# Two-layer decoder with attention, mixture of experts and ternary feed-forward

A Trainium2 kernel in raw Bass, and a series of changes to it. Each change is traced through the code, then its result is given.

The kernel runs two tile streams, `pre` (two narrow attention stages) and `post` (wide attention, narrow attention and a ternary feed-forward), with a mixture of eight experts between them. Each engine has its own program, and semaphores, many of them wrapped by `Mark`, order the engines against each other. The expert part goes through steps `EARLY` to `LAST - 1`: PE projects gates and ups and later the downs, ACT applies `Silu` and copies, and DVE multiplies, subtracts ACT's high-part copies to make the low parts and accumulates into `XR`. Expert weights are transposed through PSUM banks 6 and 7. The ternary weights in `FCW` are quantized on DVE, transposed by `fct` through the same two banks and copied into `FCT`, which the `post` stream reads.

## The inputs

The reference program's inputs, by name, type and shape:

~~~text
x: float32 [16, 64, 128]
ctx_1024: float32 [16, 64, 128]
mask_Bx1x1xS2_ik0: int32 [16, 1, 1, 64]
L0_attn_wq: float32 [128, 128]
L0_attn_bq: float32 [128]
L0_attn_wk: float32 [128, 128]
L0_attn_bk: float32 [128]
L0_attn_wv: float32 [128, 128]
L0_attn_bv: float32 [128]
L0_attn_wp: float32 [128, 128]
L0_attn_bp: float32 [128]
L0_xattn_Wq: float32 [128, 128]
L0_xattn_bq: float32 [128]
L0_xattn_Wk: float32 [128, 128]
L0_xattn_bk: float32 [128]
L0_xattn_Wv: float32 [128, 128]
L0_xattn_bv: float32 [128]
L0_xattn_Wo: float32 [128, 128]
L0_xattn_bo: float32 [128]
L0_ffn_gate_w: float32 [8, 128]
L0_ffn_wg: float32 [8, 512, 128]
L0_ffn_wu: float32 [8, 512, 128]
L0_ffn_wd: float32 [8, 128, 512]
L1_attn_W_qkv: float32 [128, 3072]
L1_attn_W_out: float32 [1024, 128]
L1_xattn_Wq: float32 [128, 128]
L1_xattn_Wk: float32 [128, 128]
L1_xattn_Wv: float32 [128, 128]
L1_xattn_Wo: float32 [128, 128]
L1_ffn_W_fc: float32 [512, 128]
L1_ffn_ln_w: float32 [512]
L1_ffn_ln_b: float32 [512]
L1_ffn_W_proj: float32 [128, 512]
~~~

## The kernel

This version passes the check below. Parts that the changes do not touch are left out, as marked.

~~~python
from contextlib import ExitStack
import numpy as np
import concourse.bass as bass
from concourse import mybir
F32 = mybir.dt.float32
BF16 = mybir.dt.bfloat16
F32R = mybir.dt.float32r
I32 = mybir.dt.int32
U32 = mybir.dt.uint32
ALU = mybir.AluOpType
ACT = mybir.ActivationFunctionType
AX = mybir.AxisListType
P = 128
BATCH, SEQ = 16, 64
NT = BATCH * SEQ // P
HEADS = 16
DH = 8
DW = 64
PAIRS = HEADS // 2
EXPERTS, INNER = 8, 512
CH = INNER // P
BANK = 512
LN_EPS = 1e-5
C_ID, C_COS, C_SIN, C_HEAD, C_CAUSAL, C_IOTA, C_FILL0, C_FILL1, C_ONES, C_HALF, C_END = (
    0, 128, 192, 256, 264, 328, 336, 464, 592, 720, 722)
CAUSAL_FILL = -(2.0 ** 100)
# ... lines 27 to 53 left out
def decoder_kernel(nc, A, out):
    with ExitStack() as ctx:
        def sb(name, shape, dt=F32):
            return ctx.enter_context(nc.sbuf_tensor(name, shape, dt))
        def sem(name):
            return ctx.enter_context(nc.semaphore(name))
        running = {}
        class Mark:
            def __init__(self, name, total=0):
                if name not in running:
                    running[name] = [sem(name), 0]
                self.sem, self.base = running[name]
                running[name][1] += total
            def at(self, n):
                return self.sem, self.base + n
        def bc(ap, axis, n):
            shape = list(ap.shape)
            shape.insert(axis, n)
            return ap.unsqueeze(axis).to_broadcast(shape)
        table = nc.inline_tensor(constants(), "shape_constants").ap()
        PS = ctx.enter_context(nc.psum_tensor("banks", [P, 8, BANK], F32))
        B_S, B_PT, B_Y, B_OX, B_K, B_Q = 0, 2, 4, 5, 6, 7
        cst = sb("cst", [P, C_END])
        X = sb("X", [P, NT, P])
        XR = sb("XR", [P, NT, P])
        XT = sb("XT", [P, NT * P])
        CT = sb("CT", [P, NT * P])
        WT = sb("WT", [P, 12, P])
        PR = sb("PR", [P, 2, HEADS * SEQ])
        PT = sb("PT", [P, 2, PAIRS, P])
        WQKV = sb("WQKV", [P, 3 * HEADS * DW])
        WOUT = sb("WOUT", [P, PAIRS, P])
        FCW = sb("FCW", [P, 2, CH, P])
        FCT = sb("FCT", [P, 2, CH, P])
# ... lines 88 to 98 left out
        QS = sb("QS", [P, 3, 2, P])
        TMP = sb("TMP", [P, 2, 4, SEQ])
        TC = sb("TC", [P, 2, 4, SEQ])
        TS = sb("TS", [P, 2, 4, SEQ])
        KT = sb("KT", [P, 2, 2, SEQ])
        KB = sb("KB", [P, 2, 2, 8, SEQ])
        VB = sb("VB", [P, 3, PAIRS, 2, 2, DH + 1])
# ... lines 106 to 109 left out
        R = sb("R", [P, 2, P])
# ... lines 111 to 124 left out
        pk = sb("pk", [P, 4, NT])
        comb = sb("comb", [P, 2, NT, EXPERTS])
        gam = sb("gam", [P, 8])
        U = sb("U", [P, 10240])
        XS = sb("XS", [P, 2, NT * P], F32R)
        WS = sb("WS", [P, 2, 3, 2, BANK], F32R)
        HS = sb("HS", [P, 2, 2, CH, BANK], F32R)
        ident = cst[:, C_ID:C_ID + P]
        def region(start, size, pattern=None, **k):
            v = U[:, start:start + size]
            return v.rearrange(pattern, **k) if pattern else v
        RAWW = region(0, 1536, "p (w f) -> p w f", w=12)
        CTXR = region(1536, 1024, "p (t f) -> p t f", t=NT)
        mki = region(2560, 512).bitcast(I32).rearrange("p (t k) -> p t k", t=NT)
        mri = U[0:6, 3072:3584].bitcast(I32).rearrange("p (t k) -> p t k", t=NT)
        RAW = region(4096, 6144, "p (n w i) -> p n w i", n=4, w=3)
        SG = PR[:, 0, :].rearrange("p (k t) -> p k t", k=2)
        HF = PR[:, 1, :].rearrange("p (k t) -> p k t", k=2)
        YE = PT[:, 1].rearrange("p r q -> p (r q)")[:, 0:BANK]
        FA = PT[:, 0].rearrange("p (n c) q -> p n (c q)", n=2)
        QK = region(0, 4096, "p (n c u t) -> p n c u t", n=2, c=2, u=PAIRS)
        VW = region(4096, 6144, "p (n b u a d) -> p n b u a d", n=3, b=2, u=PAIRS, a=2)
        YW = [XR, WT[:, 0:PAIRS, :]]
        FH = region(0, 1024, "p (n i) -> p n i", n=2)
        FN = region(1024, 1024, "p (n i) -> p n i", n=2)
        FT = region(2048, 1024, "p (n c t) -> p n c t", n=2, c=CH)
# ... lines 151 to 169 left out
        WNAMES = ["L0_attn_wq", "L0_attn_wk", "L0_attn_wv", "L0_attn_wp",
# ... lines 171 to 173 left out
        class Transposes:
            def __init__(self, name, groups, banks):
                self.groups, self.banks = groups, banks
                self.mm, self.copied = sem(name + "_transposed"), [sem(name + "_copied_act"), sem(name + "_copied_dve")]
            def pe(self, pe, some=None):
                for g in some or range(len(self.groups)):
                    waits, blocks, _ = self.groups[g]
                    for s, v in waits:
                        pe.wait_ge(s, v)
                    last = g - len(self.banks)
                    if last >= 0:
                        pe.wait_ge(self.copied[last % 2], last // 2 + 1)
                    bank = self.banks[g % len(self.banks)]
                    for n, (src, k) in enumerate(blocks):
                        m = pe.transpose(PS[:, bank, n * P:n * P + k], src, ident[0:k, 0:k])
                    m.then_inc(self.mm, 1)
            def copies(self, eng, part, some=None):
                for g in some or range(len(self.groups)):
                    if g % 2 != part:
                        continue
                    _, blocks, dst = self.groups[g]
                    eng.wait_ge(self.mm, g + 1)
                    src = PS[:, self.banks[g % len(self.banks)], 0:sum(k for _, k in blocks)]
                    if part == 0:
                        eng.activation(dst, src, ACT.Copy).then_inc(self.copied[0], 1)
                    else:
                        eng.tensor_copy(dst, src).then_inc(self.copied[1], 1)
            def done(self, eng, n=None):
                n = len(self.groups) if n is None else n
                eng.wait_ge(self.copied[0], (n + 1) // 2)
                if n > 1:
                    eng.wait_ge(self.copied[1], n // 2)
        def x_group(g):
            return ([(s_cst, 16), (s_x, 16)], [(X[:, 4 * g + j, :], P) for j in range(4)], XT[:, BANK * g:BANK * (g + 1)])
        def w_group(g):
            return ([(s_w, 16 * 9)] if g else [(s_w0, 16 * 4)], [(RAWW[:, 4 * g + j, :], P) for j in range(4)],
                    WT[:, 4 * g:4 * g + 4, :].rearrange("p w f -> p (w f)"))
        def c_group(g):
            return ([(s_ctx, 16)], [(CTXR[:, 4 * g + j, :], P) for j in range(4)], CT[:, BANK * g:BANK * (g + 1)])
        first = Transposes("first", [x_group(0), w_group(0), x_group(1)], [0, 1, 2])
        later = Transposes("later", [c_group(0), c_group(1), w_group(1), w_group(2),
                                      ([], [(gw[:, :], 8)], gwT[:, :])], [2, 3, 5])
        fct = Transposes("ternary", [([(s_tern, 1 + n)], [(FCW[:, n, c, :], P) for c in range(CH)],
                                      FCT[:, n, :, :].rearrange("p c f -> p (c f)")) for n in range(2)], [6, 7])
        class Norm:
            def __init__(self, name):
                self.r = Mark("residual_summed", 0 if name == "experts" else NT)
                self.st = Mark("stats_made", NT)
                self.mv = Mark("variance_made", NT)
                self.ve = Mark("eps_added", NT)
                self.rstd = Mark("rstd_made", NT)
                self.ln = Mark("normed", NT)
                self.xmm = Mark("x_transposed", NT)
                self.xev = Mark("xT_copied", NT)
                self.xr = Mark("bias_added", NT)
            def stats(self, dve, i, src):
                dve.bn_stats(stats[:, i % 2, :], src).then_inc(self.st.sem, 1)
                dve.wait_ge(*self.st.at(i + 1))
                dve.bn_aggr(mv[:, i % 2, :], stats[:, i % 2, :]).then_inc(self.mv.sem, 1)
            def rsqrt(self, pool, i):
# ... lines 234 to 236 left out
                pool.tensor_tensor(rstd[:, i % 2, :], ve[:, i % 2, :], half[:, :], ALU.pow).then_inc(self.rstd.sem, 1)
            def apply(self, dve, i, src):
                dve.wait_ge(*self.rstd.at(i + 1))
                dve.tensor_scalar(X[:, i, :], src, mv[:, i % 2, 0:1], rstd[:, i % 2, :],
                                  ALU.subtract, ALU.mult).then_inc(self.ln.sem, 1)
                dve.wait_ge(*self.ln.at(i + 1))
        class Stage:
            def none(self, eng, job):
                pass
# ... lines 246 to 250 left out
            def qkw_copies(self, eng, part, job):
                pass
# ... lines 253 to 263 left out
            def x_act(self, act, job):
                i = job.i
                act.wait_ge(*self.norm.xmm.at(i + 1))
                act.activation(XT[:, i * P:(i + 1) * P], PS[:, B_OX, 2 * P:3 * P], ACT.Copy).then_inc(self.norm.xev.sem, 1)
# ... lines 268 to 277 left out
            def ln_dve(self, dve, job):
                self.norm.apply(dve, job.i, R[:, job.i % 2, :])
            def rsqrt_pool(self, pool, job):
                self.norm.rsqrt(pool, job.i)
            def max_dve(self, dve, job):
                i, n = job.i, job.n
                dve.wait_ge(*self.s_mm.at(i + 1))
                s = PS[:, B_S:B_S + 2, :].rearrange("q g (h k) -> q (g h) k", k=SEQ)
                dve.tensor_reduce(mx[:, n % 2, :], s, AX.X, ALU.max).then_inc(self.max.sem, 1)
                dve.wait_ge(*self.max.at(i + 1))
                if job.ago(2):
                    dve.wait_ge(*job.ago(2).p_used())
# ... lines 290 to 297 left out
            def exp_act(self, act, job):
                act.wait_ge(*self.sub.at(job.i + 1))
                p = PR[:, job.n % 2, :]
                act.activation(p, p, ACT.Exp, scale=self.scale).then_inc(self.exp.sem, 1)
# ... lines 302 to 318 left out
            def p_used(self, i):
                return self.t_mm.at(2 * i + 2)
            def pt_read(self, i, m):
                return self.pt.at(2 * i + m + 1)
            def s_read(self, i):
                return self.sub.at(i + 1)
        class Narrow(Stage):
            def __init__(self, name, w, src, rope=False, bias=None, fill=None, row=None, next_row=None):
                self.w, self.src, self.rope, self.bias, self.fill = w, src, rope, bias, fill
                self.row, self.next_row, self.scale = row, next_row, float(DH) ** -0.5
                r = NT if rope else 0
                self.k_mm, self.q_mm, self.v_mm = Mark("k_projected", NT), Mark("q_projected", NT), Mark("v_projected", NT)
                self.tmpk, self.tmpq, self.cosd, self.shuf, self.sind = (
                    Mark("k_copied", r), Mark("q_copied", r), Mark("times_cos", r), Mark("pairs_swapped", r), Mark("times_sin", r))
                self.k_ready, self.q_ready, self.v_ready = Mark("k_ready", NT), Mark("q_ready", NT), Mark("v_ready", NT)
                self.kb, self.s_mm = Mark("k_blocks_made", 2 * NT), Mark("scored", NT)
                self.max, self.sub, self.exp = Mark("row_max_made", NT), Mark("max_subtracted", NT), Mark("exponentials_made", NT)
                self.t_mm, self.pt, self.pv = Mark("p_transposed", 2 * NT), Mark("pT_copied", 2 * NT), Mark("v_weighed", NT)
                self.rec, self.yn, self.y_mm = Mark("reciprocals_made", NT), Mark("y_normalized", NT), Mark("y_transposed", NT)
                self.yt, self.o_mm = Mark("yT_copied", NT), Mark("y_projected", NT)
                self.norm = Norm(name)
            def pt_used(self, i):
                return self.pv.at(i + 1)
            def y_read(self, i):
                return self.yn.at(i + 1)
            def qk_read(self, i):
                return [(self.tmpk if self.rope else self.k_ready).at(i + 1), (self.tmpq if self.rope else self.q_ready).at(i + 1)]
# ... lines 346 to 404 left out
            def v_read(self, i):
                return [self.v_ready.at(i + 1)]
# ... lines 407 to 414 left out
            def o_pe(self, pe, job):
                pe.wait_ge(*self.yt.at(job.i + 1))
                pe.matmul(PS[:, B_OX, P:2 * P], yT[:, job.n % 2, :], WT[:, self.w + 3, :],
                          start=True, stop=True).then_inc(self.o_mm.sem, 1)
# ... lines 419 to 506 left out
            def kt_used(self, i):
                return self.kb.at(2 * i + 2)
# ... lines 509 to 532 left out
            def kb_used(self, i):
                return self.s_mm.at(i + 1)
# ... lines 535 to 550 left out
        class Wide(Stage):
            wide = True
            def __init__(self, name):
                self.scale, self.row = float(DW) ** -0.5, None
                self.f_mm, self.f_act, self.f_dve = Mark("wide_projected"), Mark("wide_copied_act"), Mark("wide_copied_dve")
                self.s_mm = Mark("scored", NT)
                self.max, self.sub, self.exp = Mark("row_max_made", NT), Mark("max_subtracted", NT), Mark("exponentials_made", NT)
                self.sum, self.rec, self.pn = Mark("wide_summed", NT), Mark("reciprocals_made", NT), Mark("wide_p_normalized", NT)
                self.t_mm, self.pt, self.pv = Mark("p_transposed", 2 * NT), Mark("pT_copied", 2 * NT), Mark("v_weighed", 2 * NT)
                self.yt, self.o_mm = Mark("yT_copied", 2 * NT), Mark("y_projected", NT)
                self.norm = Norm(name)
            def pt_used(self, i):
                return self.pv.at(2 * i + 2)
            def y_read(self, i):
                return self.yt.at(2 * i + 2)
            def kt_used(self, i):
                return self.s_mm.at(i + 1)
            kb_used = kt_used
            def v_read(self, i):
                return self.fills_read(self.v_fill(i) + 1)
            def fills_read(self, f):
                return [self.f_act.at(f // 2 + 1), self.f_dve.at((f + 1) // 2)]
            def qk_read(self, i):
                return self.fills_read(self.qk_fill(i) + 3)
            def qk_fill(self, i):
                return 6 * i - 2 if i else 0
            def v_fill(self, i):
                return 6 * i + 8 if i < NT - 1 else 6 * NT - 2
# ... lines 579 to 640 left out
            def va_pe(self, pe, job):
                self.weigh(pe, job, 0)
            def vb_pe(self, pe, job):
                self.weigh(pe, job, 1)
# ... lines 645 to 655 left out
            def copy(self, eng, part, o, s):
                return eng.activation(o, s, ACT.Copy) if part == 0 else eng.tensor_copy(o, s)
# ... lines 658 to 684 left out
            def yb_act(self, act, job):
                self.ya_act(act, job, 1)
# ... lines 687 to 700 left out
        class Ternary(Stage):
            def __init__(self, name):
                self.row = None
                self.abs, self.gsum, self.thr, self.low = (
                    Mark("magnitudes_summed"), Mark("magnitude_totals_made"), Mark("thresholds_made"), Mark("negatives_found"))
                self.h_mm, self.gelu, self.st, self.mv = (
                    Mark("hidden_projected"), Mark("gelu_made"), Mark("hidden_stats_made"), Mark("hidden_variance_made"))
                self.ve, self.rstd, self.n = Mark("hidden_eps_added"), Mark("hidden_rstd_made"), Mark("hidden_normed")
                self.t_mm, self.ht, self.o_mm = Mark("hidden_transposed"), Mark("hiddenT_copied"), Mark("ternary_projected")
                self.norm = Norm(name)
            def s_read(self, i):
                return self.gelu.at(i + 1)
            def magnitudes(self, dve):
                dve.wait_ge(s_fc, 64)
                for n in range(2):
                    dve.tensor_reduce(gam[:, n:n + 1], FCW[:, n].rearrange("p c f -> p (c f)"), AX.X, ALU.add,
                                      apply_absolute_value=True).then_inc(self.abs.sem, 1)
            def totals(self, pe, bank_read):
                pe.wait_ge(*bank_read)
                pe.wait_ge(*self.abs.at(2))
                pe.matmul(PS[:, 6, 0:2], cst[:, C_ONES:C_ONES + P], gam[:, 0:2], start=True, stop=True)\
                    .then_inc(self.gsum.sem, 1)
            def thresholds(self, dve):
                dve.wait_ge(*self.gsum.at(1))
                for s in (0.5, -0.5):
                    k = 2 if s > 0 else 4
                    dve.tensor_scalar(gam[:, k:k + 2], PS[:, 6, 0:2], s / (P * INNER), s * 1e-6, ALU.mult, ALU.add)\
                       .then_inc(self.thr.sem, 1)
            def quantize(self, dve):
                dve.wait_ge(*self.thr.at(2))
                for n in range(2):
                    w = FCW[:, n].rearrange("p c f -> p (c f)")
                    dve.tensor_scalar(FA[:, n, :], w, gam[:, 4 + n:5 + n], None, ALU.is_lt).then_inc(self.low.sem, 1)
                dve.wait_ge(*self.low.at(2))
                for n in range(2):
                    w = FCW[:, n].rearrange("p c f -> p (c f)")
                    dve.scalar_tensor_tensor(w, w, gam[:, 2 + n:3 + n], FA[:, n, :], ALU.is_gt, ALU.subtract)\
                       .then_inc(s_tern, 1)
            def s_pe(self, pe, job):
                i = job.i
                pe.wait_ge(*self.input.xev.at(i + 1))
                if i < 2:
                    pe.wait_ge(*job.ago(i + 1).s_read())
                else:
                    pe.wait_ge(*self.gelu.at(i - 1))
                pe.matmul(PS[:, B_S + i % 2, :], XT[:, P * i:P * (i + 1)], FCT[:, 0].rearrange("p c f -> p (c f)"),
                          start=True, stop=True).then_inc(self.h_mm.sem, 1)
            def t_pe(self, pe, job):
                pass
            def pt_act(self, act, job):
                pass
            def max_dve(self, dve, job):
                pass
# ... lines 754 to 808 left out
            def x_pe(self, pe, job):
                pass
            def x_act(self, act, job):
                pass
        class Tile:
            def __init__(self, stage, i, n, stream):
                self.stage, self.i, self.n, self.stream = stage, i, n, stream
            def ago(self, k):
                return self.stream[self.n - k] if self.n >= k else None
            @property
            def before(self):
                return self.ago(1)
            @property
            def after(self):
                return self.stream[self.n + 1] if self.n + 1 < len(self.stream) else None
            @property
            def after2_any(self):
                return self.stream[self.n + 2] if self.n + 2 < len(self.stream) else None
            @property
            def after2(self):
                t = self.after2_any
                return t if t and not isinstance(t.stage, Ternary) and not t.stage.wide else None
            def p_used(self):
                return self.stage.p_used(self.i)
            def pt_used(self):
                return self.stage.pt_used(self.i)
            def pt_read(self, m):
                return self.stage.pt_read(self.i, m)
            def s_read(self):
                return self.stage.s_read(self.i)
            def y_read(self):
                return self.stage.y_read(self.i)
            def v_read(self):
                return self.stage.v_read(self.i)
            def kt_used(self):
                return self.stage.kt_used(self.i)
            def kb_used(self):
                return self.stage.kb_used(self.i)
            def x_read(self):
                return self.stage.norm.xev.at(self.i + 1)
            def r_read(self):
                return self.stage.norm.r.at(self.i + 1)
        def stream_of(*stages):
            tiles = []
            for st in stages:
                for i in range(NT):
                    tiles.append(Tile(st, i, len(tiles), tiles))
            return tiles
        DEPTH = 6
        def at(tiles, j):
            return tiles[j] if 0 <= j < len(tiles) else None
        def stream_pe(pe, tiles, extra):
            for j in range(len(tiles) + DEPTH):
                a = at(tiles, j - 2)
                if a:
# ... lines 864 to 892 left out
        def stream_act(act, tiles, extra):
            for j in range(len(tiles) + DEPTH):
                y = at(tiles, j - 5)
                if y:
# ... lines 897 to 920 left out
        def stream_dve(dve, tiles, extra):
            for j in range(len(tiles) + DEPTH):
                y = at(tiles, j - 5)
                if y:
# ... lines 925 to 950 left out
        def stream_pool(pool, tiles):
            for j in range(len(tiles) + DEPTH):
                b = at(tiles, j - 1)
                if b:
                    b.stage.blocks_pool(pool, b)
                b = at(tiles, j)
                if b:
                    b.stage.cos_pool(pool, b)
                t = at(tiles, j - 3)
                if t:
                    t.stage.norm_pool(pool, t)
                    t.stage.hidden_pool(pool, t)
                y = at(tiles, j - 5)
                if y:
                    y.stage.rsqrt_pool(pool, y)
                x = at(tiles, j - 6)
                if x:
                    x.stage.bias_pool(pool, x)
        def nothing(eng, j, late):
            pass
        ROUNDS = [(0, 0), (1, 0), (0, 1), (1, 1)] + [(e, h) for e in range(2, EXPERTS) for h in range(2)]
        STEPS = 4 * len(ROUNDS)
        TERNARY = 42
        def down_step(m):
            return m + 7 - min(2, max(0, (m - 8) // 12))
        def turn_step(k):
            return down_step(4 * k + 3) + 2
        LAST = turn_step(len(ROUNDS) - 1) + 2
        class Experts:
            def __init__(self, prev):
                self.prev = prev
                self.gate_mm, self.gate_read = Mark("logits_made"), Mark("logits_copied")
                self.top, self.topi = Mark("logits_sorted"), Mark("experts_ranked")
                self.diff, self.e2, self.den = Mark("logit_difference_made"), Mark("second_exponential_made"), Mark("pair_sum_made")
                self.p1, self.p2, self.oh, self.comb = (
                    Mark("first_weight_made"), Mark("second_weight_made"), Mark("choices_made"), Mark("expert_weights_made"))
                self.g_mm, self.u_mm, self.silu, self.mul = (
                    Mark("gates_projected"), Mark("ups_projected"), Mark("silu_made"), Mark("hidden_made"))
                self.d_mm, self.acc = Mark("downs_projected"), Mark("expert_added")
                self.w_mm, self.w_hi, self.w_lo = (
                    Mark("expert_weights_transposed"), Mark("weights_high_made"), Mark("weights_low_made"))
                self.x_hi, self.x_lo = Mark("x_high_made"), Mark("x_low_made")
                self.h_hi, self.h_lo = Mark("hidden_high_made"), Mark("hidden_low_made")
                self.y_cp, self.y_mm = Mark("expert_output_copied"), Mark("expert_output_transposed")
                self.norm = Norm("experts")
            PARTS = ((0, 0), (0, 1), (1, 0))
            def weights_free(self, eng, g):
                e, w = g // 3, g % 3
                if e >= 2:
                    steps = 4 * (ROUNDS.index((e - 2, 1)) + 1)
                    eng.wait_ge(*(self.g_mm, self.u_mm, self.d_mm)[w].at(steps))
            def weights_pe(self, pe, g):
                e = g // 3
                if g % 3 == 0:
                    pe.wait_ge(s_raw[e % 4], 48 * (e // 4 + 1))
                if g >= 2:
                    pe.wait_ge(*self.w_lo.at(g - 1))
                for c in range(CH):
                    m = pe.transpose(PS[:, 6 + g % 2, P * c:P * (c + 1)], RAW[:, e % 4, g % 3, P * c:P * (c + 1)], ident)
                m.then_inc(self.w_mm.sem, 1)
            def weights_act(self, act, g):
                act.wait_ge(*self.w_mm.at(g + 1))
                self.weights_free(act, g)
                act.activation(WS[:, g // 3 % 2, g % 3, 0, :], PS[:, 6 + g % 2, :], ACT.Copy).then_inc(self.w_hi.sem, 1)
            def weights_dve(self, dve, g):
                dve.wait_ge(*self.w_hi.at(g + 1))
                w = WS[:, g // 3 % 2, g % 3]
                dve.tensor_tensor(w[:, 1, :], PS[:, 6 + g % 2, :], w[:, 0, :], ALU.subtract).then_inc(self.w_lo.sem, 1)
            def later_weights(self, n):
                for e in range(2, EXPERTS):
                    steps = 4 * (ROUNDS.index((e - 2, 1)) + 1)
                    if n == steps + (4 if e == 3 else 1):
                        return [3 * e, 3 * e + 1]
                    if n == down_step(steps - 1) + 1:
                        return [3 * e + 2]
                return []
            def gate_up(self, pe, n):
                k, c = n // 4, n % 4
                e, h = ROUNDS[k]
                if c == 0:
                    pe.wait_ge(*self.w_lo.at(3 * e + 2))
                    pe.wait_ge(*self.x_lo.at(h + 1))
                if n >= 2:
# ... lines 1034 to 1040 left out
            def down(self, pe, m):
                k, c = m // 4, m % 4
                pe.wait_ge(*self.h_lo.at(m + 1))
                if c == 0:
                    pe.wait_ge(*self.w_lo.at(3 * ROUNDS[k][0] + 3))
                if c == 0 and k >= 2:
                    pe.wait_ge(*self.acc.at(4 * (k - 1)))
                for q, (a, b) in enumerate(self.PARTS):
                    t = pe.matmul(PS[:, 4 + k % 2, :], WS[:, ROUNDS[k][0] % 2, 2, a, P * c:P * (c + 1)], HS[:, k % 2, b, c, :],
                                  start=(c == 0 and q == 0), stop=(c == CH - 1 and q == 2))
                t.then_inc(self.d_mm.sem, 1)
# ... lines 1052 to 1056 left out
            def turn_act(self, act, k):
                act.wait_ge(*self.d_mm.at(4 * k + 4))
                if k >= 1:
                    act.wait_ge(*self.y_mm.at(k))
                act.activation(YE, PS[:, 4 + k % 2, :], ACT.Copy).then_inc(self.y_cp.sem, 1)
            def step_pe(self, pe, n):
                if n == 0:
                    last = pre[-1]
                    pe.wait_ge(*last.s_read())
                    pe.wait_ge(*last.pt_read(1))
                if n < STEPS:
                    self.gate_up(pe, n)
                for m in range(STEPS):
                    if down_step(m) == n:
                        self.down(pe, m)
                for k in range(len(ROUNDS)):
                    if turn_step(k) == n:
                        self.turn_pe(pe, k)
                for g in self.later_weights(n):
                    if g == 6:
                        pe.wait_ge(*self.gate_read.at(1))
                    if g == 3 * (EXPERTS - 1) + 1:
                        pe.wait_ge(*fc.thr.at(2))
                    self.weights_pe(pe, g)
                if n == TERNARY + 5:
                    fc.totals(pe, self.w_lo.at(3 * (EXPERTS - 1)))
                if n == TERNARY + 16:
                    pe.wait_ge(*self.w_lo.at(3 * EXPERTS))
                    fct.pe(pe)
            def step_act(self, act, n):
                if n < STEPS:
                    act.wait_ge(*self.g_mm.at(n + 1))
                    if n >= 2:
                        act.wait_ge(*self.mul.at(n - 1))
                    act.activation(SG[:, n % 2, :], PS[:, n % 2, :], ACT.Silu).then_inc(self.silu.sem, 1)
                if 1 <= n <= STEPS:
                    self.hidden_high(act, n - 1)
                for k in range(len(ROUNDS)):
                    if turn_step(k) == n + 1:
                        self.turn_act(act, k)
                for g in self.later_weights(n):
                    self.weights_act(act, g)
                if n == TERNARY + 16:
                    fct.copies(act, 0)
                if n == 9:
                    act.wait_ge(*self.diff.at(1))
                    act.activation(pk[:, 1, :], pk[:, 0, :], ACT.Exp).then_inc(self.e2.sem, 1)
            def step_dve(self, dve, n):
                if n < STEPS:
                    dve.wait_ge(*self.silu.at(n + 1))
                    dve.wait_ge(*self.u_mm.at(n + 1))
                    if n >= 2:
                        dve.wait_ge(*self.h_lo.at(n - 1))
                    dve.tensor_tensor(HF[:, n % 2, :], PS[:, 2 + n % 2, :], SG[:, n % 2, :], ALU.mult).then_inc(self.mul.sem, 1)
                if 1 <= n <= STEPS:
                    self.hidden_low(dve, n - 1)
                for g in self.later_weights(n):
                    self.weights_dve(dve, g)
                for k in range(len(ROUNDS)):
                    if turn_step(k) == n - 1:
                        self.accumulate(dve, k)
                if n == turn_step(len(ROUNDS) - 2) + 2:
                    self.statistics(dve, 0)
                if n == 10:
                    self.route(dve)
                if n == TERNARY:
                    fc.magnitudes(dve)
                if n == TERNARY + 5:
                    fc.thresholds(dve)
                if n == TERNARY + 7:
                    fc.quantize(dve)
                if n == TERNARY + 16:
                    fct.copies(dve, 1)
            def x_high(self, act, h):
                act.wait_ge(*self.prev.xev.at(4 * h + 4))
                act.activation(XS[:, 0, BANK * h:BANK * (h + 1)], XT[:, BANK * h:BANK * (h + 1)], ACT.Copy)\
                   .then_inc(self.x_hi.sem, 1)
            def x_low(self, dve, h):
                dve.wait_ge(*self.x_hi.at(h + 1))
                x = slice(BANK * h, BANK * (h + 1))
                dve.tensor_tensor(XS[:, 1, x], XT[:, x], XS[:, 0, x], ALU.subtract).then_inc(self.x_lo.sem, 1)
            def pe(self, pe):
                pe.wait_ge(*self.prev.xev.at(NT))
                pe.wait_ge(*self.w_lo.at(6))
                for t in range(NT):
                    m = pe.matmul(PS[:, 6, 8 * t:8 * t + 8], XT[:, P * t:P * (t + 1)], gwT[:, :], start=True, stop=True)
                m.then_inc(self.gate_mm.sem, 1)
                for n in range(EARLY, LAST):
                    self.step_pe(pe, n)
                for i in range(NT):
                    pe.wait_ge(*self.norm.ln.at(i + 1))
                    if i >= 2:
                        pe.wait_ge(*self.norm.xev.at(i - 1))
                    pe.transpose(PS[:, i % 2, 0:P], X[:, i, :], ident).then_inc(self.norm.xmm.sem, 1)
                fct.done(pe)
                pe.wait_ge(*self.norm.xev.at(NT))
            def hidden_high(self, act, n):
                k, c = n // 4, n % 4
                act.wait_ge(*self.mul.at(n + 1))
                if k >= 2:
                    act.wait_ge(*self.d_mm.at(n - 7))
                act.activation(HS[:, k % 2, 0, c, :], HF[:, n % 2, :], ACT.Copy).then_inc(self.h_hi.sem, 1)
            def hidden_low(self, dve, n):
                k, c = n // 4, n % 4
                dve.wait_ge(*self.h_hi.at(n + 1))
                dve.tensor_tensor(HS[:, k % 2, 1, c, :], HF[:, n % 2, :], HS[:, k % 2, 0, c, :], ALU.subtract)\
                   .then_inc(self.h_lo.sem, 1)
            def act(self, act):
                self.x_high(act, 1)
                for n in range(EARLY, LAST):
                    self.step_act(act, n)
                for i in range(NT):
                    act.wait_ge(*self.norm.xmm.at(i + 1))
                    act.activation(XT[:, i * P:(i + 1) * P], PS[:, i % 2, 0:P], ACT.Copy).then_inc(self.norm.xev.sem, 1)
            def largest(self, dve):
                dve.wait_ge(*self.gate_mm.at(1))
                dve.tensor_copy(lg[:, :, :].rearrange("p t e -> p (t e)"), PS[:, 6, 0:8 * NT]).then_inc(self.gate_read.sem, 1)
                dve.wait_ge(*self.gate_read.at(1))
                for t in range(NT):
                    dve.max(top[:, t, :], lg[:, t, :]).then_inc(self.top.sem, 1)
                dve.wait_ge(*self.top.at(NT))
                dve.tensor_tensor(pk[:, 0, :], top[:, :, 1], top[:, :, 0], ALU.subtract).then_inc(self.diff.sem, 1)
            def route(self, dve):
                for t in range(NT):
                    dve.max_index(topi[:, t, :], top[:, t, :], lg[:, t, :]).then_inc(self.topi.sem, 1)
                dve.wait_ge(*self.topi.at(NT))
                dve.tensor_copy(topf[:, :, :], topi[:, :, 0:2]).then_inc(self.topi.sem, 1)
                dve.wait_ge(*self.e2.at(1))
                dve.tensor_scalar(pk[:, 2, :], pk[:, 1, :], 1.0, None, ALU.add).then_inc(self.den.sem, 1)
                dve.wait_ge(*self.den.at(1))
                dve.reciprocal(pk[:, 2, :], pk[:, 2, :]).then_inc(self.p1.sem, 1)
                dve.wait_ge(*self.p1.at(1))
                dve.tensor_tensor(pk[:, 3, :], pk[:, 1, :], pk[:, 2, :], ALU.mult).then_inc(self.p2.sem, 1)
                dve.wait_ge(*self.p2.at(1))
                dve.wait_ge(*self.topi.at(NT + 1))
                for r in range(2):
                    dve.tensor_tensor(comb[:, r], bc(cst[:, C_IOTA:C_IOTA + 8], 1, NT), bc(topf[:, :, r], 2, 8),
                                      ALU.is_equal).then_inc(self.oh.sem, 1)
                dve.wait_ge(*self.oh.at(2))
                for r in range(2):
                    dve.tensor_tensor(comb[:, r], comb[:, r], bc(pk[:, 2 + r, :], 2, 8), ALU.mult).then_inc(self.oh.sem, 1)
                dve.wait_ge(*self.oh.at(4))
                dve.tensor_tensor(comb[:, 0], comb[:, 0], comb[:, 1], ALU.add).then_inc(self.comb.sem, 1)
                dve.wait_ge(*self.comb.at(1))
            def accumulate(self, dve, k):
                dve.wait_ge(*self.y_mm.at(k + 1))
                e, h = ROUNDS[k]
                if k >= 1:
                    dve.wait_ge(*self.acc.at(4 * k))
                for j in range(4):
                    t = 4 * h + j
                    dve.scalar_tensor_tensor(XR[:, t, :], PS[:, 4 + k % 2, P * j:P * (j + 1)], comb[:, 0, t, e:e + 1],
                                             (X if e == 0 else XR)[:, t, :], ALU.mult, ALU.add).then_inc(self.acc.sem, 1)
            def dve(self, dve):
                self.largest(dve)
                self.x_low(dve, 1)
                for n in range(EARLY, LAST):
                    self.step_dve(dve, n)
                self.statistics(dve, 1)
                self.apply(dve, 0)
                self.apply(dve, 1)
            def statistics(self, dve, h):
                norm = self.norm
                dve.wait_ge(*self.acc.at(4 * (len(ROUNDS) - 1 + h)))
                for i in range(4 * h, 4 * h + 4):
                    dve.bn_stats(st8[:, i, :], XR[:, i, :]).then_inc(norm.st.sem, 1)
                for i in range(4 * h, 4 * h + 4):
                    dve.wait_ge(*norm.st.at(i + 1))
                    dve.bn_aggr(mv8[:, i, :], st8[:, i, :]).then_inc(norm.mv.sem, 1)
            def apply(self, dve, h):
                norm = self.norm
                dve.wait_ge(*norm.rstd.at(4 * h + 4))
                for i in range(4 * h, 4 * h + 4):
                    dve.tensor_scalar(X[:, i, :], XR[:, i, :], mv8[:, i, 0:1], rstd8[:, i, :],
                                      ALU.subtract, ALU.mult).then_inc(norm.ln.sem, 1)
            def pool(self, pool):
                pool.wait_ge(*self.w_mm.at(3 * EXPERTS))
                pool.memset(VW, 0.0).then_inc(s_wz, 1)
                norm = self.norm
                for h in range(2):
                    t = slice(4 * h, 4 * h + 4)
                    pool.wait_ge(*norm.mv.at(4 * h + 4))
                    pool.tensor_scalar(ve8[:, t, :], mv8[:, t, 1:2], LN_EPS, None, ALU.add).then_inc(norm.ve.sem, 4)
                    pool.wait_ge(*norm.ve.at(4 * h + 4))
                    pool.tensor_tensor(rstd8[:, t, :], ve8[:, t, :], bc(half[:, :], 1, 4), ALU.pow).then_inc(norm.rstd.sem, 4)
        a0 = Narrow("self0", 0, XT, rope=True, bias=0, row=0, next_row=1)
        a0.res, a0.input = Mark("first_residual_made"), None
        a1 = Narrow("cross0", 4, CT, bias=1, fill=0, row=1)
        a1.res, a1.input = a0.norm.xr, a0.norm
        moe = Experts(a1.norm)
        wide = Wide("wide")
        wide.input = moe.norm
        a2 = Narrow("cross1", 8, CT, fill=1)
        a2.input = wide.norm
        fc = Ternary("ternary")
        fc.input = a2.norm
        pre, post = stream_of(a0, a1), stream_of(wide, a2, fc)
        NB = 6
        DRAIN = len(pre)
        FIRST = {18: ([], [0]), 19: ([1], [2]), 20: ([3], [4]), 21: ([5], [6])}
        EARLY = 7
# ... lines 1258 to 1273 left out
        def pre_act(act, j, late):
            if j == 1 and not late:
                later.copies(act, 0)
            if not late and j - DRAIN in (0, 1, 2):
                for g in (2 * (j - DRAIN), 2 * (j - DRAIN) + 1):
# ... lines 1279 to 1287 left out
        def pre_dve(dve, j, late):
            if j == 1 and not late:
                later.copies(dve, 1)
            if j == 2 and not late:
                masks(dve)
# ... lines 1293 to 1305 left out
        def _(sp):
            def load(dst, src, s, **k):
                sp.dma_start(dst, src, **k).then_inc(s, 16)
# ... lines 1309 to 1332 left out
            for n, name in enumerate(("L1_ffn_ln_w", "L1_ffn_ln_b")):
                load(lnwb[:, n, :], A[name].rearrange("(c p) -> p c", c=CH), s_fc, allow_slow_non_contiguous=True)
            for e in range(4, EXPERTS):
                sp.wait_ge(*moe.w_mm.at(3 * (e - 3)))
                load_expert(e)
            out_v = out.rearrange("(t b) s f -> (b s) t f", b=2)
            for i in range(NT):
                sp.wait_ge(*fc.norm.ln.at(i + 1))
                sp.dma_start(out_v[:, i, :], X[:, i, :]).then_inc(s_out, 16)
            sp.wait_ge(s_out, 16 * NT)
# ... lines 1343 to 1360 left out
        def _(act):
            act.dma_start(cst[:, :], table).then_inc(s_cst, 16)
            load_biases(act, 0)
            first.copies(act, 0)
            act.wait_ge(s_b[0], 16 * NB)
            stream_act(act, pre, pre_act)
# ... lines 1367 to 1370 left out
        def _(dve):
# ... lines 1372 to 1375 left out
            dve.tensor_copy(fills[:, :, :], cst[0:6, C_FILL0:C_FILL0 + 2 * P].rearrange("p (l q) -> p l q", l=2))\
               .then_inc(s_bfc, 1)
            first.copies(dve, 1)
            stream_dve(dve, pre, pre_dve)
            moe.dve(dve)
            stream_dve(dve, post, nothing)
        @block.tensor
        def _(pe):
            first.pe(pe)
            first.done(pe)
            pe.wait_ge(s_bfc, 1)
            stream_pe(pe, pre, pre_pe)
            moe.pe(pe)
            stream_pe(pe, post, nothing)
def kernel(**inputs):
# ... lines 1391 to 1394 left out
    for name in inputs:
        a = np.ascontiguousarray(inputs[name])
        arrays[f"in_{name}_dram"] = a
        args[name] = nc.dram_tensor(f"in_{name}_dram", a.shape, mybir.dt.from_np(a.dtype), kind="ExternalInput").ap()
    out = nc.dram_tensor("out_0_dram", (BATCH, SEQ, P), F32, kind="ExternalOutput").ap()
# ... lines 1400 to 1403 left out
~~~

## The check

Each version is built for the chip and then run in the instruction-level simulator with its race detector on. The run must end, and the outputs must be finite and agree with the reference within bounds. A version can fail by a data race (a PSUM bank conflict among them), a semaphore race, a deadlock, NaN or inf, wrong values, a read of memory that it has not written, or a refusal by the build. The simulator fills memory that was never written with NaN and refuses most reads of bytes that still belong to an earlier tile.

## Change 1, to the kernel above

~~~diff
--- before.py
+++ after.py
@@ -720,13 +720,12 @@
                 pe.wait_ge(*self.abs.at(2))
                 pe.matmul(PS[:, 6, 0:2], cst[:, C_ONES:C_ONES + P], gam[:, 0:2], start=True, stop=True)\
                     .then_inc(self.gsum.sem, 1)
-            def thresholds(self, dve):
+            def quantize(self, dve):
                 dve.wait_ge(*self.gsum.at(1))
                 for s in (0.5, -0.5):
                     k = 2 if s > 0 else 4
                     dve.tensor_scalar(gam[:, k:k + 2], PS[:, 6, 0:2], s / (P * INNER), s * 1e-6, ALU.mult, ALU.add)\
                        .then_inc(self.thr.sem, 1)
-            def quantize(self, dve):
                 dve.wait_ge(*self.thr.at(2))
                 for n in range(2):
                     w = FCW[:, n].rearrange("p c f -> p (c f)")
@@ -970,7 +969,6 @@
             pass
         ROUNDS = [(0, 0), (1, 0), (0, 1), (1, 1)] + [(e, h) for e in range(2, EXPERTS) for h in range(2)]
         STEPS = 4 * len(ROUNDS)
-        TERNARY = 42
         def down_step(m):
             return m + 7 - min(2, max(0, (m - 8) // 12))
         def turn_step(k):
@@ -1075,14 +1073,9 @@
                 for g in self.later_weights(n):
                     if g == 6:
                         pe.wait_ge(*self.gate_read.at(1))
-                    if g == 3 * (EXPERTS - 1) + 1:
-                        pe.wait_ge(*fc.thr.at(2))
                     self.weights_pe(pe, g)
-                if n == TERNARY + 5:
-                    fc.totals(pe, self.w_lo.at(3 * (EXPERTS - 1)))
-                if n == TERNARY + 16:
-                    pe.wait_ge(*self.w_lo.at(3 * EXPERTS))
-                    fct.pe(pe)
+                if n == 60:
+                    fc.totals(pe, self.w_lo.at(3 * EXPERTS))
             def step_act(self, act, n):
                 if n < STEPS:
                     act.wait_ge(*self.g_mm.at(n + 1))
@@ -1096,8 +1089,6 @@
                         self.turn_act(act, k)
                 for g in self.later_weights(n):
                     self.weights_act(act, g)
-                if n == TERNARY + 16:
-                    fct.copies(act, 0)
                 if n == 9:
                     act.wait_ge(*self.diff.at(1))
                     act.activation(pk[:, 1, :], pk[:, 0, :], ACT.Exp).then_inc(self.e2.sem, 1)
@@ -1119,14 +1110,10 @@
                     self.statistics(dve, 0)
                 if n == 10:
                     self.route(dve)
-                if n == TERNARY:
+                if n == 50:
                     fc.magnitudes(dve)
-                if n == TERNARY + 5:
-                    fc.thresholds(dve)
-                if n == TERNARY + 7:
+                if n == 62:
                     fc.quantize(dve)
-                if n == TERNARY + 16:
-                    fct.copies(dve, 1)
             def x_high(self, act, h):
                 act.wait_ge(*self.prev.xev.at(4 * h + 4))
                 act.activation(XS[:, 0, BANK * h:BANK * (h + 1)], XT[:, BANK * h:BANK * (h + 1)], ACT.Copy)\
@@ -1143,6 +1130,7 @@
                 m.then_inc(self.gate_mm.sem, 1)
                 for n in range(EARLY, LAST):
                     self.step_pe(pe, n)
+                fct.pe(pe)
                 for i in range(NT):
                     pe.wait_ge(*self.norm.ln.at(i + 1))
                     if i >= 2:
@@ -1165,6 +1153,7 @@
                 self.x_high(act, 1)
                 for n in range(EARLY, LAST):
                     self.step_act(act, n)
+                fct.copies(act, 0)
                 for i in range(NT):
                     act.wait_ge(*self.norm.xmm.at(i + 1))
                     act.activation(XT[:, i * P:(i + 1) * P], PS[:, i % 2, 0:P], ACT.Copy).then_inc(self.norm.xev.sem, 1)
@@ -1215,6 +1204,7 @@
                 self.statistics(dve, 1)
                 self.apply(dve, 0)
                 self.apply(dve, 1)
+                fct.copies(dve, 1)
             def statistics(self, dve, h):
                 norm = self.norm
                 dve.wait_ge(*self.acc.at(4 * (len(ROUNDS) - 1 + h)))
~~~

The change moves the ternary weight preparation later: magnitudes, totals and a merged `quantize` run at steps 50, 60 and 62, and the `fct` transposes and copies follow the expert loop. Two things are to be checked: whether banks 6 and 7 are free of expert-weight and threshold reads when `totals` and `fct.pe` write them, and whether each engine's new order lets every `fct` wait be met.

`weights_pe` writes `PS[:, 6 + g % 2, ...]` for 24 groups, and `weights_dve` adds one to `w_lo` per group after waiting for the ACT copy's `w_hi`. `down_step(47)` is 52, so the last group, 23, is issued at step 53. At step 60 `fc.totals(pe, self.w_lo.at(3 * EXPERTS))` waits for 24, so ACT and DVE have read both banks before the sums enter bank 6. `quantize` reads those sums twice, waits for `self.thr.at(2)`, and only then adds to `s_tern`. The `fct` groups wait for `s_tern` at 1 and 2, so both banks are free.

PE reaches `fct.pe` after step 71. The `s_tern` increments come from DVE step 62, which needs `gsum` from PE step 60, which needs `abs` at 2 from DVE step 50. The transposes raise `fct.mm` to 2. ACT's copy waits for 1 ahead of its `XT` copies; DVE's copy waits for 2 after `self.apply(dve, 1)`. `fct.done` then needs one increment from each copy, and every wait is met.

Verdict: it passes the check.

Result: the version passed the check.

## Change 2, on top of change 1

~~~diff
--- before.py
+++ after.py
@@ -720,12 +720,13 @@
                 pe.wait_ge(*self.abs.at(2))
                 pe.matmul(PS[:, 6, 0:2], cst[:, C_ONES:C_ONES + P], gam[:, 0:2], start=True, stop=True)\
                     .then_inc(self.gsum.sem, 1)
-            def quantize(self, dve):
+            def thresholds(self, dve):
                 dve.wait_ge(*self.gsum.at(1))
                 for s in (0.5, -0.5):
                     k = 2 if s > 0 else 4
                     dve.tensor_scalar(gam[:, k:k + 2], PS[:, 6, 0:2], s / (P * INNER), s * 1e-6, ALU.mult, ALU.add)\
                        .then_inc(self.thr.sem, 1)
+            def quantize(self, dve):
                 dve.wait_ge(*self.thr.at(2))
                 for n in range(2):
                     w = FCW[:, n].rearrange("p c f -> p (c f)")
@@ -969,6 +970,7 @@
             pass
         ROUNDS = [(0, 0), (1, 0), (0, 1), (1, 1)] + [(e, h) for e in range(2, EXPERTS) for h in range(2)]
         STEPS = 4 * len(ROUNDS)
+        TERNARY = 42
         def down_step(m):
             return m + 7 - min(2, max(0, (m - 8) // 12))
         def turn_step(k):
@@ -1089,6 +1091,8 @@
                         self.turn_act(act, k)
                 for g in self.later_weights(n):
                     self.weights_act(act, g)
+                if n == TERNARY + 16:
+                    fct.copies(act, 0)
                 if n == 9:
                     act.wait_ge(*self.diff.at(1))
                     act.activation(pk[:, 1, :], pk[:, 0, :], ACT.Exp).then_inc(self.e2.sem, 1)
@@ -1130,7 +1134,6 @@
                 m.then_inc(self.gate_mm.sem, 1)
                 for n in range(EARLY, LAST):
                     self.step_pe(pe, n)
-                fct.pe(pe)
                 for i in range(NT):
                     pe.wait_ge(*self.norm.ln.at(i + 1))
                     if i >= 2:
@@ -1153,7 +1156,6 @@
                 self.x_high(act, 1)
                 for n in range(EARLY, LAST):
                     self.step_act(act, n)
-                fct.copies(act, 0)
                 for i in range(NT):
                     act.wait_ge(*self.norm.xmm.at(i + 1))
                     act.activation(XT[:, i * P:(i + 1) * P], PS[:, i % 2, 0:P], ACT.Copy).then_inc(self.norm.xev.sem, 1)
@@ -1204,7 +1206,6 @@
                 self.statistics(dve, 1)
                 self.apply(dve, 0)
                 self.apply(dve, 1)
-                fct.copies(dve, 1)
             def statistics(self, dve, h):
                 norm = self.norm
                 dve.wait_ge(*self.acc.at(4 * (len(ROUNDS) - 1 + h)))
~~~

The change splits `thresholds` out of `quantize`, defines `TERNARY`, moves `fct.copies(act, 0)` into `step_act`, and drops the calls to `fct.pe` and `fct.copies(dve, 1)` after the loops. Two things are to be checked: whether `fc.thr` reaches 2 for the wait in `quantize`, and whether `fct.mm` and `fct.copied` reach the counts that `fct.copies` and `fct.done` wait for.

The two `tensor_scalar` instructions that add to `thr` now sit in `thresholds`. `step_dve` at `n == 62` calls `fc.quantize(dve)`, and the diff adds the method without adding a call. `quantize` waits on `self.thr.at(2)` with its two increments moved out of it. That is a fault, but it stands at DVE step 62.

`TERNARY + 16` is 58. At step 58 ACT issues its 59th `Silu` and then `fct.copies(act, 0)`, which waits for `fct.mm` at 1. The diff deletes `fct.pe(pe)`, the call whose transposes raise `fct.mm`. Group 0 of those transposes would also wait for `s_tern` at 1, which `quantize` adds at DVE step 62.

ACT's 60th `Silu` belongs to step 59 and stands behind the blocked copy. DVE at step 59 waits on `self.silu.at(n + 1)`, which is 60, so it never arrives at step 62. The copy waits for transposes that this version no longer issues, and DVE waits for ACT. The program stops before the `thr` wait or the lost `copied[1]` increment is met.

Verdict: it deadlocks.

Result: the version deadlocked.

~~~text
DeadlockException: Deadlock detected!
simulate(): machine quiescent with 6 timeline(s) still parked — deadlock:
  Core 0: ACT is stuck at I-1366 (Activation, kernel.py:198): ternary_transposed (Sem129) is 0 and must be >= 1. Nothing found on this core adds to it.
  Core 0: SP is stuck at I-113 (DMACopy, kernel.py:1332): normed (Sem161) is 16 and must be >= 41. DVE I-2958 (TensorScalarPtr, kernel.py:1221) would add 1, but comes 56 instructions after I-2871, where DVE is stuck; 31 more instructions would add to it.
  Core 0: DVE is stuck at I-2871 (EventSemaphore, just before kernel.py:1105): silu_made (Sem179) is 59 and must be >= 60. ACT I-1369 (Activation, kernel.py:1086) would add 1, but comes 2 instructions after I-1366, where ACT is stuck; 4 more instructions would add to it.
[cut]
~~~

## Change 3, on top of change 1

~~~diff
--- before.py
+++ after.py
@@ -969,11 +969,11 @@
             pass
         ROUNDS = [(0, 0), (1, 0), (0, 1), (1, 1)] + [(e, h) for e in range(2, EXPERTS) for h in range(2)]
         STEPS = 4 * len(ROUNDS)
+        LAST = STEPS + 6
         def down_step(m):
-            return m + 7 - min(2, max(0, (m - 8) // 12))
+            return m + 7 - min(4, max(0, (m - 8) // 12))
         def turn_step(k):
             return down_step(4 * k + 3) + 2
-        LAST = turn_step(len(ROUNDS) - 1) + 2
         class Experts:
             def __init__(self, prev):
                 self.prev = prev
@@ -1106,8 +1106,8 @@
                 for k in range(len(ROUNDS)):
                     if turn_step(k) == n - 1:
                         self.accumulate(dve, k)
-                if n == turn_step(len(ROUNDS) - 2) + 2:
-                    self.statistics(dve, 0)
+                if n == STEPS + 2:
+                    self.norms(dve, 0)
                 if n == 10:
                     self.route(dve)
                 if n == 50:
@@ -1136,7 +1136,6 @@
                     if i >= 2:
                         pe.wait_ge(*self.norm.xev.at(i - 1))
                     pe.transpose(PS[:, i % 2, 0:P], X[:, i, :], ident).then_inc(self.norm.xmm.sem, 1)
-                fct.done(pe)
                 pe.wait_ge(*self.norm.xev.at(NT))
             def hidden_high(self, act, n):
                 k, c = n // 4, n % 4
@@ -1201,11 +1200,9 @@
                 self.x_low(dve, 1)
                 for n in range(EARLY, LAST):
                     self.step_dve(dve, n)
-                self.statistics(dve, 1)
-                self.apply(dve, 0)
-                self.apply(dve, 1)
                 fct.copies(dve, 1)
-            def statistics(self, dve, h):
+                self.norms(dve, 1)
+            def norms(self, dve, h):
                 norm = self.norm
                 dve.wait_ge(*self.acc.at(4 * (len(ROUNDS) - 1 + h)))
                 for i in range(4 * h, 4 * h + 4):
@@ -1213,8 +1210,6 @@
                 for i in range(4 * h, 4 * h + 4):
                     dve.wait_ge(*norm.st.at(i + 1))
                     dve.bn_aggr(mv8[:, i, :], st8[:, i, :]).then_inc(norm.mv.sem, 1)
-            def apply(self, dve, h):
-                norm = self.norm
                 dve.wait_ge(*norm.rstd.at(4 * h + 4))
                 for i in range(4 * h, 4 * h + 4):
                     dve.tensor_scalar(X[:, i, :], XR[:, i, :], mv8[:, i, 0:1], rstd8[:, i, :],
~~~

The change shortens the down-projection lag and `LAST`, fuses `statistics` and `apply` into `norms`, puts `fct.copies(dve, 1)` before the second `norms`, and removes `fct.done(pe)`. Two things are to be checked: whether both `FCT` copies are ordered before the PE reads `FCT` without `fct.done`, and whether every `down`, turn and `accumulate` falls before `LAST` and before the `norms` call that needs it.

`fct.copies(act, 0)` writes `FCT[:, 0]` ahead of ACT's eight `XT` copies. `fct.copies(dve, 1)` writes `FCT[:, 1]` ahead of the twelve instructions of `self.norms(dve, 1)`. The Trainium skill, page "PSUM — Partial Sum Buffer", states that ScalarE and VectorE queues are strict FIFO and that attached increments fire on completion. Before the `post` stream PE waits for `norm.ln` up to 8, whose last four come from that `norms`, and for `self.norm.xev.at(NT)`, the eighth `XT` copy. Both `FCT` copies stand ahead of completions PE has awaited.

With the cap at 4, `down_step(63)` is 66, `turn_step(15)` is 68 and the last `accumulate` is at 69; `LAST` is 70. `turn_step(14)` is 64, so `accumulate` at step 65 brings `acc` to 60, which `norms(dve, 0)` awaits at step 66. The second `norms` awaits 64, reached at 69. Each `down(m)` runs at step m + 3 or later, while DVE makes `h_lo` m + 1 at step m + 1. The shortened schedule supplies each count in time.

Verdict: it passes the check.

Result: the version passed the check.

## Change 4, on top of change 3

~~~diff
--- before.py
+++ after.py
@@ -969,11 +969,12 @@
             pass
         ROUNDS = [(0, 0), (1, 0), (0, 1), (1, 1)] + [(e, h) for e in range(2, EXPERTS) for h in range(2)]
         STEPS = 4 * len(ROUNDS)
-        LAST = STEPS + 6
+        TERNARY = 42
         def down_step(m):
-            return m + 7 - min(4, max(0, (m - 8) // 12))
+            return m + 7 - min(2, max(0, (m - 8) // 12))
         def turn_step(k):
             return down_step(4 * k + 3) + 2
+        LAST = turn_step(len(ROUNDS) - 1) + 2
         class Experts:
             def __init__(self, prev):
                 self.prev = prev
~~~

The change defines `TERNARY`, caps the shift in `down_step` at 2 instead of 4, and computes `LAST` from `turn_step` again. Two things are to be checked: whether every turn and `accumulate` of the last round falls inside `range(EARLY, LAST)`, and whether DVE issues the `accumulate` calls that bring `acc` to 60 before `norms(dve, 0)` waits for it at `STEPS + 2`.

With the cap at 2, `down_step(63)` is 63 + 7 - 2 = 68, so `turn_step(15)` is 70 and `LAST` is 72. PE turns round 15 at step 70 and DVE's `accumulate` for it falls at step 71. `range(EARLY, LAST)` ends at 71, so the last round lies inside the loop.

`self.norms(dve, 0)` is called at `n == STEPS + 2`, step 66, and begins by waiting for `acc` at `4 * (len(ROUNDS) - 1 + h)`, which is 60. Each `accumulate` adds four, at the step where `turn_step(k) == n - 1`. `turn_step(13)` is 62, so round 13 is added at step 63 and `acc` stands at 56. `turn_step(14)` is 64 + 2 = 66, so round 14 is added at step 67.

The four missing increments are DVE instructions behind the wait in DVE's own program. DVE waits at step 66 for what it issues at step 67. `norm.ln` is never raised by this stage, PE's first `X` transpose waits on `norm.ln.at(1)`, and ACT's `XT` copies wait for PE.

Verdict: it deadlocks.

Result: the version deadlocked.

~~~text
DeadlockException: Deadlock detected!
simulate(): machine quiescent with 29 timeline(s) still parked — deadlock:
  core 0 I-113: parked on SemWait { wait: SyncWait { sync_type: semaphore, id: 161, ant_name: Some("normed"), wait_mode: sem_ge_imm, wait_value: Some(41), wait_reg: None }, receive_overhead_ns: 0 }
  core 0 I-1410: parked on SemWait { wait: SyncWait { sync_type: semaphore, id: 162, ant_name: Some("x_transposed"), wait_mode: sem_ge_imm, wait_value: Some(17), wait_reg: None }, receive_overhead_ns: 8 }
  core 0 I-1412: parked on DeviceAcquire { device: Engine { engine: Activation, component: WAIT_STAGE }, role: OTHER, parts: DeviceParts { mask: 65535, mode: 0 } }
  core 0 I-1414: parked on DeviceAcquire { device: Engine { engine: Activation, component: WAIT_STAGE }, role: OTHER, parts: DeviceParts { mask: 65535, mode: 0 } }
[cut]
~~~

## Change 5, on top of change 3

~~~diff
--- before.py
+++ after.py
@@ -1152,7 +1152,6 @@
                 self.x_high(act, 1)
                 for n in range(EARLY, LAST):
                     self.step_act(act, n)
-                fct.copies(act, 0)
                 for i in range(NT):
                     act.wait_ge(*self.norm.xmm.at(i + 1))
                     act.activation(XT[:, i * P:(i + 1) * P], PS[:, i % 2, 0:P], ACT.Copy).then_inc(self.norm.xev.sem, 1)
~~~

The change deletes the `fct.copies(act, 0)` call that follows the expert steps on the scalar engine. Two things are to be checked: whether `FCT[:, 0]` is written before `Ternary.s_pe` reads it as the moving operand, and whether every remaining wait can still be met without the increment of `fct.copied[0]`.

`Transposes.copies` skips a group when `g % 2 != part`. Group 0, with destination `FCT[:, 0]`, belongs to part 0, and the deleted `fct.copies(act, 0)` issued its activation. The remaining `fct.copies(dve, 1)` takes group 1 and writes `FCT[:, 1]`. `fct.pe` still transposes `FCW[:, 0]` into bank 6, but its copy out to SBUF is gone. `Ternary.s_pe` passes `FCT[:, 0].rearrange("p c f -> p (c f)")` as the moving operand, 4 × 128 = 512 values on each partition, so tile 0 reads bytes that the copy no longer writes.

`fct.copied[0]` loses its one increment. In `pe`, `last = g - len(self.banks)` is -2 and -1 for two groups over two banks, so neither waits on it, and `moe.pe` in the version it starts from has no `fct.done`. DVE's copy waits for `fct.mm` at 2, which PE still supplies. `s_pe` waits on `xev` and on the score bank's readers. No wait holds PE back, and the matmul consumes unwritten memory.

Verdict: it reads memory that it has not written, or goes out of bounds.

Result: the version read memory that it had not written, or went out of bounds.

~~~text
RuntimeError: Attempt to read data for sbuf tensor FCT (id: 17) accessed memory that's uninitialized
~~~

## Change 6, on top of change 3

~~~diff
--- before.py
+++ after.py
@@ -1136,6 +1136,7 @@
                     if i >= 2:
                         pe.wait_ge(*self.norm.xev.at(i - 1))
                     pe.transpose(PS[:, i % 2, 0:P], X[:, i, :], ident).then_inc(self.norm.xmm.sem, 1)
+                fct.done(pe)
                 pe.wait_ge(*self.norm.xev.at(NT))
             def hidden_high(self, act, n):
                 k, c = n // 4, n % 4
~~~

The change has the tensor engine call `fct.done(pe)` after the `X` transposes and before the final `xev` wait. Two things are to be checked: whether `fct.copied[0]` and `fct.copied[1]` both reach 1 without needing PE work issued after this wait, and whether the wait stands ahead of every PE read of `FCT` in the `post` stream.

`fct.done` with two groups waits for `copied[0]` at (2 + 1) // 2 = 1 and `copied[1]` at 2 // 2 = 1. The increments hang on ACT's activation in `fct.copies(act, 0)` and DVE's `tensor_copy` in `fct.copies(dve, 1)`. Each of these waits only for `fct.mm`, at 1 and 2, which PE raises in `fct.pe` before the `X` transposes. `fct.pe` needs `s_tern` at 2, from DVE step 62. ACT's copy precedes its `XT` loop, and DVE's copy precedes `self.norms(dve, 1)`. PE gets through its eight transposes only with `norm.ln` at 8, so DVE has gone past its copy. Neither increment needs PE work placed after the new wait.

`fct.done(pe)` stands in `moe.pe`, and the tensor program runs `moe.pe(pe)` before `stream_pe(pe, post, nothing)`. `post` is `stream_of(wide, a2, fc)`, and `s_pe` of `fc` reads `FCT[:, 0]` there as the moving operand. PE issues `post` after both copies have signalled completion, so `FCT` is whole when it is read.

Verdict: it passes the check.

Result: the version passed the check.
